# A change to a kernel

A Trainium2 kernel in Tile. Each change is traced through the code before it is run; then its result is given, and at the end why.

## The inputs

From the reference program:

~~~python
kernel_name = 'mk_conv_seq_d2_conv_nchw256_82dc86'
~~~

The reference program's inputs, by name, type and shape:

~~~text
x: float32 [2, 256, 64, 64]
L0_conv_conv_w: float32 [64, 256, 3, 3]
L0_conv_conv_b: float32 [64]
L0_conv_bn_gamma: float32 [64]
L0_conv_bn_beta: float32 [64]
L0_conv_bn_mean: float32 [64]
L0_conv_bn_var: float32 [64]
L0_conv_prelu_w: float32 [1]
L1_conv_g_w: float32 [128, 256]
L1_conv_g_b: float32 [128]
L1_conv_theta_w: float32 [128, 256]
L1_conv_theta_b: float32 [128]
L1_conv_phi_w: float32 [128, 256]
L1_conv_phi_b: float32 [128]
L1_conv_wf_w: float32 [1, 256]
L1_conv_wf_b: float32 [1]
L1_conv_wz_w: float32 [256, 128]
L1_conv_wz_b: float32 [256]
L1_conv_bn_gamma: float32 [256]
L1_conv_bn_beta: float32 [256]
L1_conv_bn_mean: float32 [256]
L1_conv_bn_var: float32 [256]
~~~

## The kernel

This version passes the check below. Parts that the changes do not touch are left out, as marked.

~~~python
from contextlib import ExitStack
import concourse.bass as bass
from concourse import mybir
from concourse.bass import ds, ts
from concourse.masks import make_identity
from concourse._compat import with_exitstack
F32 = mybir.dt.float32
BF16 = mybir.dt.bfloat16
I32 = mybir.dt.int32
U32 = mybir.dt.uint32
I16 = mybir.dt.int16
AF = mybir.ActivationFunctionType
ALU = mybir.AluOpType
AX = mybir.AxisListType
PSUM = bass.MemoryType.PSUM
DRAM = bass.MemoryType.DRAM
P = 128
HW = 64
N = HW * HW
CB = 512
NCB = N // CB
NT = N // P
CT = 2
CR = 64
CI = 128
G = 2
EPS = 1e-5
HALVINGS = 26
KB = 4
UN = 2 * CB
NU = N // UN
TINY = 2.0**-60
STEEP = 2.0**40
SLACK = 2.0**-8
SLACK_REL = 2.0**-14
CG = CI + 3
CS = 2 * CI + 1
TH = 16
NR = 16
AHEAD = 0.7
HH = HW // 2
PARTS = [(0, 17), (17, 33), (33, 49), (49, 64)]
def both_layers(tc, a, out):
    nc = tc.nc
    with ExitStack() as keep:
        flag = keep.enter_context(tc.tile_pool(name="flag", bufs=1))
        rows_i = flag.tile([1, 1], I32, name="rows_i")
        sparse_path(tc, a, out, rows_i)
        n = nc.values_load(
            rows_i[0:1, 0:1],
            min_val=0,
            max_val=1 << 16,
            skip_runtime_bounds_check_because="a count of rows",
        )
        with tc.If(n > 0):
            dense_path(
                tc, a["x"], a["conv_w"], a["vec0"], a["g_wt"], a["g_b"], a["theta_w"], a["phi_w"],
                a["vec_ci"], a["wz_wt"], a["vec1"], out,
            )
class Beside:
    def __init__(self):
        self.pieces, self.flows, self.now = [], [], 0.0
        self.busy = {"D": 0.0, "A": 0.0}
# ... lines 64 to 92 stand in the diff
        self.now += dt
        while self.pieces and self.pieces[0][0] <= self.now:
            self.pieces.pop(0)[1]()
        while self.go():
            pass
    def rest(self):
        while self.pieces:
            self.pieces.pop(0)[1]()
    def end(self):
        self.rest()
        while self.flows:
            if not self.go():
                self.now += 0.5
@with_exitstack
def sparse_path(ctx: ExitStack, tc, a, out, rows_i):
    nc = tc.nc
    x = a["x"]
    B = x.shape[0]
    const = ctx.enter_context(tc.tile_pool(name="const", bufs=1))
    xpool = ctx.enter_context(tc.tile_pool(name="xpool", bufs=1))
    one = ctx.enter_context(tc.tile_pool(name="one", bufs=1))
    room = ctx.enter_context(tc.tile_pool(name="room", bufs=1))
    work = ctx.enter_context(tc.tile_pool(name="work", bufs=2))
    small = ctx.enter_context(tc.tile_pool(name="small", bufs=1))
    dram = ctx.enter_context(tc.tile_pool(name="dram", bufs=1, space=DRAM))
    ps_sim = ctx.enter_context(tc.tile_pool(name="ps_sim", bufs=3, space=PSUM))
    ps_av = ctx.enter_context(tc.tile_pool(name="ps_av", bufs=2, space=PSUM))
    ctx.enter_context(tc.manual_schedule())
    wu = one.tile([P, CT * 15, CR], F32, name="wu", tag="wu")
    w_sb = wu[:, 0 : CT * 9].rearrange("p (k t) o -> p k t o", k=CT)
    for kc in range(CT):
        nc.scalar.dma_start(out=w_sb[:, kc], in_=a["conv_w"][ts(kc, P)])
    v0 = const.tile([P, 6], F32, name="v0")
    nc.scalar.dma_start(out=v0, in_=a["vec0"])
    xbs = one.tile([P, B, KB, CT * P], F32, name="xbs", tag="xb")
    xs = []
    for b in range(B):
        x_sb = xpool.tile([P, CT, N], F32, name=f"x_{b}")
        xv = x[b].rearrange("(k p) n -> p k n", p=P)
        for r0, r1 in PARTS:
            for kc in range(CT):
                cols = ds(r0 * HW, (r1 - r0) * HW)
                nc.sync.dma_start(out=x_sb[:, kc, cols], in_=xv[:, kc, cols])
        xs.append(x_sb)
    v1 = const.tile([P, 5, CT], F32, name="v1")
    nc.sync.dma_start(out=v1, in_=a["vec1"])
    vci = const.tile([P, 5], F32, name="vci")
    nc.sync.dma_start(out=vci, in_=a["vec_ci"])
    gw_sb = const.tile([P, CT, CG], F32, name="gw_sb")
    nc.sync.dma_start(out=gw_sb[:, :, 0:CI], in_=a["g_wt"].rearrange("(k p) o -> p k o", p=P))
    gb_sb = const.tile([P, CG], F32, name="gb_sb")
    nc.sync.dma_start(out=gb_sb[:, 0:CI], in_=a["g_b"].to_broadcast((P, CI)))
    wz_sb = const.tile([P, CT * P], F32, name="wz_sb")
    nc.sync.dma_start(out=wz_sb, in_=a["wz_wt"])
    tp = room.tile([P, 3, CT * P], F32, name="tp", tag="S6")
# ... lines 148 to 152 left out
    wb = tp[:, 2].rearrange("p (d o) -> p d o", d=2)
    wc = small.tile([P, CT, CI], F32, name="wc", tag="wc")
    def weights():
# ... lines 156 to 162 left out
        for d in range(2):
            nc.vector.tensor_copy(wb[:, d], vci[:, 2 + d : 3 + d].to_broadcast([P, CI]))
        for kc in range(CT):
            nc.vector.tensor_copy(wc[:, kc], b1[:, kc : kc + 1].to_broadcast([P, CI]))
# ... lines 167 to 185 left out
    us = wu[:, CT * 9 :].rearrange("p (d k y) o -> p d k y o", d=2, k=CT)
# ... lines 187 to 196 left out
    def combine(b, vs, part, engine, edge, between=lambda: None):
        r0, r1 = PARTS[part]
        xe = xs[b].rearrange("p k (h w d) -> p k h w d", w=HH, d=2)[:, :, r0:r1]
        x0, x1 = xe[:, :, :, :, 0], xe[:, :, :, :, 1]
        v = [t[:, :, r0:r1] for t in vs]
        for kc in range(CT):
            engine.tensor_tensor(
# ... lines 204 to 206 left out
        for kc in range(CT):
            engine.tensor_tensor(
# ... lines 209 to 212 left out
        for kc in range(CT):
            engine.tensor_tensor(out=v[1][:, kc], in0=x0[:, kc], in1=x1[:, kc], op=ALU.add)
        for kc in range(CT):
            engine.tensor_tensor(out=v[2][:, kc], in0=x1[:, kc], in1=x0[:, kc], op=ALU.subtract)
    def pairs(b):
        return [room.tile([P, CT, HW, HH], F32, name=f"v{j}_{b}", tag=f"S{j}") for j in range(4)]
    def conv(b, vs, beside, ahead):
        e = room.tile([P, NCB, CB], F32, name=f"e_{b}", tag=f"S{4 + b}")
        R = CB // HW
        for jp in range(NCB // 2):
            ahead(jp)
            ps = ps_sim.tile([P, 4, R * HH], F32, name=f"cv_{b}_{jp}", tag="sim")
            for j in (0, 3, 1, 2):
                for i, (dy, kc) in enumerate((dy, kc) for dy in (1, 0, 2) for kc in range(CT)):
                    for h in range(2):
                        r = R * (2 * jp + h)
                        r0, r1 = max(r, 1 - dy), min(r + R, HW + 1 - dy)
                        nc.tensor.matmul(
                            ps[ts(h, CR), j, (r0 - r) * HH : (r1 - r) * HH],
                            lhsT=taps(j, kc, dy),
                            rhs=vs[j][:, kc, r0 + dy - 1 : r1 + dy - 1],
# ... lines 234 to 240 left out
            y = work.tile([P, R * HH, 2], F32, name=f"y_{b}_{jp}", tag="wb")
            nc.vector.scalar_tensor_tensor(y[:, :, 0], ps[:, 0], s0, c[:, 0], ALU.mult, ALU.add)
            nc.vector.scalar_tensor_tensor(y[:, :, 1], ps[:, 3], ns0, c[:, 0], ALU.mult, ALU.add)
# ... lines 244 to 247 left out
            nc.vector.tensor_scalar(t, y, 0.0, prelu, ALU.min, ALU.mult)
# ... lines 249 to 252 left out
    def thresholds(b, e, beside):
        et = dram.tile([N, CR], F32, name=f"et_{b}")
# ... lines 255 to 267 left out
            sq = work.tile([P, 2, 4, CR], F32, name=f"sq_{b}_{jp}", tag="wb")
# ... lines 269 to 272 left out
        nc.vector.tensor_scalar(thr, d, 1.0 - SLACK_REL, -1.0 - SLACK, ALU.mult, ALU.add)
        nthr = small.tile([P, NT], F32, name=f"nthr_{b}", tag="nthr", bufs=2)
        nc.vector.tensor_scalar_mul(nthr, thr, -1.0)
        lim = small.tile([P, NT], F32, name=f"lim_{b}", tag="lim", bufs=2)
        nc.vector.tensor_scalar(lim, d, 1.5 * SLACK_REL, 1.0 + 1.5 * SLACK, ALU.mult, ALU.add)
        return et, thr, nthr, lim
# ... lines 279 to 283 left out
    def survey(b, e, thr, nthr, lim, beside):
        over = small.tile([P, NT // 2, NU], F32, name=f"over_{b}", tag="over")
        m8 = one.tile([P, NT // 2, NU * 8], F32, name=f"top_{b}", tag="top")
        for i in range(0, NT, 2):
            for q in range(NU):
# ... lines 289 to 303 left out
        nc.vector.tensor_tensor(tot, tot, lim.rearrange(two, d=2)[:, :, 0], ALU.is_le)
        nc.vector.tensor_scalar(flag[:, :, 0], tot, -1.0, 1.0, ALU.mult, ALU.add)
        nc.vector.tensor_tensor(
            m8, m8, thr.rearrange(two, d=2)[:, :, 1:2].to_broadcast([P, NT // 2, NU * 8]), ALU.is_gt
# ... lines 308 to 312 left out
    def listed(b, et, flag, got, beside, where):
        d = {}
        def counts():
            pp = ps_av.tile([P, 3, P], F32, name=f"pp_{b}", tag="av")
# ... lines 317 to 320 left out
            nc.vector.tensor_tensor_scan(run, onesq[:, 0:NT], pp[:, 1, 0:NT], 0.0, ALU.mult, ALU.add)
            nc.vector.tensor_scalar(left[:, b, 0:1], run[:, NT - 1 : NT], float(KB * P), None, ALU.is_gt)
# ... lines 323 to 326 left out
            nc.vector.tensor_scalar(keep, pp[0:NT, 2], -1.0, 2.0, ALU.mult, ALU.add)
# ... lines 328 to 332 left out
            nc.vector.scalar_tensor_tensor(lo, hi, -float(P), pos, ALU.mult, ALU.add)
            off = small.tile([P, NT], F32, name=f"off_{b}", tag="off")
            nc.vector.tensor_scalar(off, flag, -float(2 * N), float(2 * N), ALU.mult, ALU.add)
            nc.vector.tensor_add(lo, lo, off)
            om = room.tile([P, 2, N], BF16, name=f"om_{b}", tag="S6")
            ohl = om[:, 0].rearrange("p (t q) -> p t q", q=P)
            nc.vector.tensor_tensor(
                ohl,
                iota[:, None, :].to_broadcast([P, NT, P]),
                lo[:, :, None].to_broadcast([P, NT, P]),
# ... lines 343 to 345 left out
            nc.vector.tensor_tensor(
                ohh,
                iota[:, None, 0:KB].to_broadcast([P, NT, KB]),
                hi[:, :, None].to_broadcast([P, NT, KB]),
# ... lines 350 to 352 left out
            nc.vector.tensor_mul(val[:, :, 0], ohh, iota[:, 0:NT, None].to_broadcast([P, NT, KB]))
            nc.vector.tensor_scalar(val[:, :, 1], ohh, lane, None, ALU.mult)
            nc.vector.tensor_copy(val[:, :, 2], ohh)
            d.update(ohl=ohl, val=val, keep=keep, mask=om[:, 1])
        def keeping():
            kd = dram.tile([1, N], BF16, name=f"kd_{b}")
            nc.sync.dma_start(out=kd.rearrange("o (t p) -> (o t) p", p=P), in_=d["keep"])
            mask = d["mask"]
            nc.sync.dma_start(out=mask, in_=kd.to_broadcast((P, N)))
            got["mask"] = mask
        def numbers():
            ohl, val = d["ohl"], d["val"]
            pj = ps_av.tile([P, 3, KB], F32, name=f"pj_{b}", tag="av")
# ... lines 366 to 370 left out
            nc.vector.scalar_tensor_tensor(row, lst[:, 0], float(P), lst[:, 1], ALU.mult, ALU.add)
            idx = small.tile([P, KB], U32, name=f"idx_{b}", tag="idx")
            nc.vector.tensor_copy(idx, row)
            xb = xbs[:, b]
            eb = work.tile([P, KB, 2, CR], F32, name=f"eb_{b}", tag="wb")
# ... lines 376 to 378 left out
            for k in range(KB):
                at = bass.IndirectOffsetOnAxis(ap=idx[:, k : k + 1], axis=0)
                nc.gpsimd.indirect_dma_start(
                    out=xb[:, k],
# ... lines 383 to 385 left out
                    element_offset=b * N * CT * P,
                )
            d.update(lst=lst, xb=xb, eb=eb)
            keeping()
        def columns():
            xb, eb = d["xb"], d["eb"]
            nc.scalar.copy(eb[:, :, 1], eb[:, :, 0])
            pe = ps_av.tile([P, KB, P], F32, name=f"pe_{b}", tag="av")
            for k in range(KB):
                nc.tensor.transpose(pe[:, k], eb[:, k].rearrange("p d c -> p (d c)"), ident)
            ec = one.tile([P, KB, P], F32, name=f"ec_{b}", tag="ec")
            nc.scalar.copy(ec, pe)
            for k in range(KB):
                nc.scalar.mul(xb[:, k], xb[:, k], d["lst"][:, 2, k : k + 1])
            got.update(xb=xb, ec=ec)
# ... lines 401 to 403 left out
    def doubled(b, got, beside, at, gap):
        def part(ct, q):
            held = small.tile([P, 1], F32, name=f"held_{b}_{ct}_{q}", tag="held")
            nc.gpsimd.tensor_copy(held, beside.mark)
            xq = xs[b][:, ct, ts(q, UN)]
            nc.gpsimd.tensor_tensor(out=xq, in0=xq, in1=got["mask"][:, ts(q, UN)], op=ALU.mult)
        for q in range(NU):
            for ct in range(CT):
                beside.add(at + (CT * q + ct) * gap, lambda ct=ct, q=q: part(ct, q))
    def rows(b, e, got, beside, pace):
        mq = one.tile([P, KB, NU * 8], F32, name=f"mq_{b}", tag="mq")
        m8 = small.tile([P, KB, 8], F32, name=f"m8_{b}", tag="m8")
        zs = [room.tile([P, N], F32, name=f"z_{b}_{k}", tag=f"S{k}") for k in range(KB)]
        got.update(zs=zs)
        nbs = {}
        def one_unit(k, q):
            ps = unit(b, e, f"rw{k}", lambda h: got["ec"][ts(h, CR), k], q)
            nc.scalar.copy(zs[k][:, ts(q, UN)], ps)
            nc.vector.max(mq[:, k, ts(q, 8)], zs[k][:, ts(q, UN)])
        def threshold(k):
# ... lines 424 to 426 left out
            cs = small.tile([P, 8], F32, name=f"cs_{b}_{k}", tag="cs", bufs=2)
            nc.vector.tensor_tensor_scan(cs, onesq[:, 0:8], z8, -1.0, ALU.mult, ALU.add)
            nc.vector.tensor_mul(cs, cs, invk)
            tau = small.tile([P, 1], F32, name=f"tau_{b}_{k}", tag="tau", bufs=2)
            nc.vector.tensor_reduce(tau, cs, AX.X, ALU.max)
            nc.vector.tensor_tensor(left[:, b, 1 + k : 2 + k], z8[:, 7:8], tau, ALU.is_gt)
            nb = small.tile([P, 1], F32, name=f"nb_{b}_{k}", tag="nb", bufs=4)
            nc.vector.scalar_tensor_tensor(nb, tau, -1.0, m8[:, k, 0:1], ALU.mult, ALU.subtract)
            nbs[k] = nb
        def relu(k, q):
            z = zs[k][:, ts(q, UN)]
            if q % 2 == 0:
                nc.scalar.activation(z, z, AF.Relu, bias=nbs[k])
            else:
                nc.vector.tensor_scalar(z, z, nbs[k], 0.0, ALU.add, ALU.max)
        for k in range(KB):
            for q in range(NU):
                beside.add((k * NU + q) * pace, lambda k=k, q=q: one_unit(k, q))
            beside.add((k + 1) * NU * pace, lambda k=k: threshold(k))
            for q in range(NU):
                beside.add(((k + 1) * NU + q) * pace + 0.3, lambda k=k, q=q: relu(k, q))
    def attend(b, got, beside):
        xb, zs = got["xb"], got["zs"]
        for j in range(NCB):
            ps = ps_sim.tile([P, CT, CB], F32, name=f"av_{b}_{j}", tag="sim")
            for ct in range(CT):
                for k in range(KB):
                    nc.tensor.matmul(
                        ps[:, ct],
                        lhsT=xb[:, k, ts(ct, P)],
                        rhs=zs[k][:, ts(j, CB)],
                        start=(k == 0),
                        stop=(k == KB - 1),
                    )
                    beside.step(0.9)
            for ct in range(CT):
                dst = xs[b][:, ct, ts(j, CB)]
                nc.vector.scalar_tensor_tensor(dst, ps[:, ct], b1[:, ct : ct + 1], dst, ALU.add, ALU.add)
            beside.use("D", 1.4)
            beside.mark = dst[:, 0:1]
    def project(b, ga, m0, m1):
        ps = ps_av.tile([P, 3, CG], F32, name=f"g_{b}_{m0}", tag="av")
        for m in range(m0, m1):
            for kc in range(CT):
                nc.tensor.matmul(
                    ps[:, m - m0],
                    lhsT=xs[b][:, kc, ts(m, P)],
                    rhs=gw_sb[:, kc, :],
                    start=(kc == 0),
                    stop=(kc == CT - 1),
                )
# ... lines 478 to 501 stand in the diff
            nc.sync.dma_start(out=ov[:, ct, cols], in_=xc)
    class Ranked:
        def __init__(self, b, ga, R, at):
# ... lines 505 to 511 stand in the diff
            bs = ga[:, 0:R, CI]
            nc.vector.tensor_mul(t[:, 0], bs, bs)
            nc.vector.tensor_scalar(t[:, 0], t[:, 0], TINY * TINY, 2.0 * TINY, ALU.is_lt, ALU.mult)
            nc.vector.tensor_add(t[:, 0], t[:, 0], bs)
            for d, bits in ((1, 3), (2, 1), (3, 2)):
                nc.vector.tensor_scalar(
                    t[:, d].bitcast(I32), t[:, 0].bitcast(I32), -4, bits, ALU.bitwise_and, ALU.bitwise_or
                )
            nc.vector.tensor_copy(self.key, t[:, 3])
            self.bound = small.tile([P, 2, R], F32, name=f"bound_{b}", tag=f"bound{b}")
            nc.vector.tensor_tensor(self.bound[:, 0], t[:, 1], t[:, 2], ALU.min)
            nc.vector.tensor_tensor(self.bound[:, 1], t[:, 1], t[:, 2], ALU.max)
            nc.vector.tensor_scalar_mul(self.bound, self.bound, -STEEP)
            self.kb = self.at("kb", [P, R * P], F32)
            spread(f"k{b}", self.key, self.kb, 0, R)
            self.junk = self.at("junk", [P, 2, R * P], BF16)
            self.cnt = small.tile([P, R, 3], F32, name=f"cnt_{b}", tag=f"cnt{b}")
            nc.vector.memset(self.cnt[:, 0, 0:1], 0.0)
            self.rank = small.tile([P, R], U32, name=f"rank_{b}", tag=f"rank{b}")
            self.sg = dram.tile([R * P, CI + 2], F32, name=f"sg_{b}")
            self.tb = dram.tile([R * P + 1, CS], F32, name=f"tb_{b}")
            zero = work.tile([1, CS], F32, name=f"zero_{b}", tag="wb")
            nc.gpsimd.memset(zero, 0.0)
            nc.sync.dma_start(out=self.tb[0:1], in_=zero)
            self.a = small.tile([P, 2, NT], F32, name=f"a_{b}", tag=f"a{b}")
        def turn(self):
            nc.vector.tensor_copy(self.a[:, 0], self.ga[:, :, CI + 2])
            nc.vector.tensor_scalar_mul(self.a[:, 1], self.a[:, 0], -1.0)
        def above(self, t, on_act):
            kb, cnt = self.kb, self.cnt
            n = self.R * P
            for d, (c0, c1) in enumerate(((0, t * P), (t * P, n))):
                if c0 == c1:
                    continue
                if on_act:
                    nc.scalar.activation(
                        self.junk[:, 0, c0:c1], kb[:, c0:c1], AF.Sign, scale=STEEP,
                        bias=self.bound[:, d, t : t + 1], accum_out=cnt[:, t, d : d + 1],
                    )
                else:
                    nc.vector.tensor_scalar(
                        self.junk[:, 1, c0:c1], kb[:, c0:c1], self.key[:, t : t + 1], None,
                        (ALU.is_ge, ALU.is_gt)[d], ALU.add, accum_out=cnt[:, t, d : d + 1],
                    )
        def place(self, t, on_act):
            b, cnt = self.b, self.cnt
            nc.vector.scalar_tensor_tensor(
                self.junk[:, 1, ts(t, P)], self.kb[:, ts(t, P)], self.key[:, t : t + 1], low,
                ALU.is_equal, ALU.mult, accum_out=cnt[:, t, 2:3],
            )
            rk = small.tile([P, 1], F32, name=f"rk_{b}_{t}", tag="rk", bufs=2)
            nc.vector.tensor_add(rk, cnt[:, t, 0:1], cnt[:, t, 1:2])
            if on_act:
                nc.vector.tensor_scalar(rk, rk, 0.5, 0.5 * self.R * P, ALU.mult, ALU.add)
            nc.vector.tensor_tensor(self.rank[:, t : t + 1], rk, cnt[:, t, 2:3], ALU.add)
            nc.gpsimd.indirect_dma_start(
                out=self.sg,
                out_offset=bass.IndirectOffsetOnAxis(ap=self.rank[:, t : t + 1], axis=0),
                in_=self.ga[:, t, 0 : CI + 2],
                in_offset=None,
            )
        def load(self):
            b, R = self.b, self.R
            sv = self.sg.rearrange("(p t) c -> p t c", p=P)
            self.tab = [self.at(f"tab{h}", [P, TH, CS], F32) for h in range(R // TH)]
            for h in range(R // TH):
                nc.sync.dma_start(out=self.tab[h][:, :, 0 : CI + 2], in_=sv[:, ts(h, TH)])
            self.nxt = small.tile([P, 1], F32, name=f"nxt_{b}", tag="nxt")
            nc.vector.memset(self.nxt, -3.0e38)
            nc.sync.dma_start(out=self.nxt[0 : P - 1], in_=sv[1:P, 0, CI + 1 : CI + 2])
        def products(self, h):
            b, R, tab = self.b, self.R, self.tab[h]
            if h == 0:
                self.kr = small.tile([P, R + 2], F32, name=f"kr_{b}", tag=f"kr{b}")
                nc.vector.memset(self.kr[:, R : R + 1], 1.0)
                nc.vector.tensor_scalar_mul(self.kr[:, R + 1 : R + 2], lane, float(R))
            nc.vector.tensor_copy(self.kr[:, ts(h, TH)], tab[:, :, CI + 1])
            nc.vector.tensor_mul(
                tab[:, :, CI + 1 : CS], tab[:, :, 0:CI], tab[:, :, CI : CI + 1].to_broadcast([P, TH, CI])
            )
        def sums(self, t0, t1):
            at = lambda t: self.tab[t // TH][:, t % TH]
            for t in range(max(1, t0), t1):
                nc.vector.tensor_add(at(t), at(t), at(t - 1))
        def before(self):
            self.po = ps_av.tile([P, CB], F32, name=f"po_{self.b}", tag="av")
            nc.tensor.matmul(self.po[:, 0:CS], lhsT=tri, rhs=self.tab[-1][:, TH - 1], start=True, stop=True)
        def raised(self, h):
            tv = self.tb[1 : self.R * P + 1].rearrange("(p t) c -> p t c", p=P)
            nc.vector.tensor_add(
                self.tab[h], self.tab[h], self.po[:, None, 0:CS].to_broadcast([P, TH, CS])
            )
            nc.sync.dma_start(out=tv[:, ts(h, TH)], in_=self.tab[h])
        def limits(self):
            self.lim = small.tile([P, 2], F32, name=f"lims_{self.b}", tag=f"lims{self.b}")
            nc.vector.tensor_scalar_mul(self.lim[:, 0:1], self.kr[:, 0:1], -1.0)
# ... lines 608 to 618 stand in the diff
            for t in range(4):
                nc.tensor.matmul(self.pk[:, t], lhsT=self.oh[:, ts(t, P)], rhs=self.kr, start=True, stop=True)
        def counts(self, i):
            b, R, pk = self.b, self.R, self.pk
            above = small.tile([P, 4, R], F32, name=f"above_{b}_{i}", tag="ohh")
            na = self.a[:, 1, ts(i, 4), None].to_broadcast([P, 4, R])
            nc.vector.tensor_tensor(above, pk[:, :, 0:R], na, ALU.is_gt)
            kf = small.tile([P, 4], F32, name=f"kf_{b}_{i}", tag="kf", bufs=2)
            nc.vector.tensor_reduce(kf, above, AX.X, ALU.add)
            nc.vector.tensor_mul(kf, kf, pk[:, :, R])
            nc.vector.tensor_tensor(self.k[:, ts(i, 4)], kf, pk[:, :, R + 1], ALU.add)
        def fetch(self, t):
            if t == 0:
                self.r = self.at("r", [P, TH, CS], F32)
            nc.gpsimd.indirect_dma_start(
                out=self.r[:, t % TH],
                out_offset=None,
                in_=self.tb,
                in_offset=bass.IndirectOffsetOnAxis(ap=self.k[:, t : t + 1], axis=0),
            )
        def taken(self, i, rest=None):
            b, r, mine = self.b, self.r, range(4 * i, 4 * i + 4)
            yield 0.0, "D", 1.1
            for t in mine:
                rt = r[:, t % TH]
# ... lines 644 to 650 stand in the diff
            for t in mine:
                if t + TH < NT:
                    self.fetch(t + TH)
            ps = ps.rearrange("p t c -> p (t c)")
            def scaled(yT):
                if rest is None:
                    nc.scalar.activation(yT, ps, AF.Identity, scale=1.0 / N)
                else:
# ... lines 659 to 665 stand in the diff
                    break
# ... lines 667 to 679 stand in the diff
            self.load()
            yield 8.0, "D", 2.4
            self.products(0)
            for h in range(1, R // TH):
                yield 0.0, "D", 2.4
# ... lines 685 to 704 stand in the diff
            for t in range(TH):
# ... lines 706 to 720 stand in the diff
        for q in range(NU):
            py = ps_sim.tile([P, UN], F32, name=f"py_{q}", tag="sim")
            for m in range(NR, NT):
                nc.scalar.activation(
                    f[:, m % 4, :], ab[:, ts(q, UN)], AF.Relu, bias=ga[:, m, CI : CI + 1]
                )
                for h in range(2):
                    nc.tensor.matmul(
                        py[:, ts(h, CB)],
                        lhsT=ga[:, m, 0:CI],
                        rhs=f[:, m % 4, ts(h, CB)],
                        start=(m == NR),
                        stop=(m == NT - 1),
                    )
                beside.step(1.75, A=1.16)
            beside.use("A", 1.1)
            nc.scalar.activation(rest()[:, ts(q, UN)], py, AF.Identity, scale=1.0 / N)
    def on_dve(out, x, f):
        nc.vector.tensor_scalar_mul(out, x, f)
    def on_pool(out, x, f):
        nc.gpsimd.tensor_scalar_mul(out, x, f)
    got = [{}, {}]
    beside = Beside()
    v = pairs(0)
    combine(0, v, 0, nc.vector, on_dve, tap_sums)
    s0 = const.tile([P, 1], F32, name="s0")
    b0 = const.tile([P, 1], F32, name="b0")
    nc.vector.tensor_scalar_add(s0, v0[:, 4:5], EPS)
    nc.scalar.activation(s0, s0, AF.Sqrt)
    nc.vector.reciprocal(s0, s0)
    nc.vector.tensor_mul(s0, s0, v0[:, 1:2])
    nc.vector.tensor_sub(b0, v0[:, 0:1], v0[:, 3:4])
    nc.vector.tensor_mul(b0, b0, s0)
    nc.vector.tensor_add(b0, b0, v0[:, 2:3])
    ns0 = const.tile([P, 1], F32, name="ns0")
    nc.vector.tensor_scalar_mul(ns0, s0, -1.0)
    prelu = v0[:, 5:6]
    combine(0, v, 1, nc.vector, on_dve)
    ident = const.tile([P, P], F32, name="ident")
    make_identity(nc, ident)
    onesq = const.tile([P, P], F32, name="onesq")
    nc.vector.memset(onesq, 1.0)
    tri = const.tile([P, P], F32, name="tri")
    nc.gpsimd.affine_select(
        out=tri, in_=onesq, pattern=[[1, P]], compare_op=ALU.is_gt, fill=0.0, base=0, channel_multiplier=-1
    )
    def counted(name, n, by_partition):
        t = const.tile([P, n], I32, name=f"{name}_i")
        nc.gpsimd.iota(t, pattern=[[0 if by_partition else 1, n]], base=0, channel_multiplier=int(by_partition))
        return t
    def as_f32(name, t, n):
        f = const.tile([P, n], F32, name=name)
        nc.vector.tensor_copy(f, t[:, 0:n])
        return f
    un_i = counted("un", P, False)
    iota = as_f32("iota", un_i, P)
    lane = as_f32("lane", counted("lane", 1, True), 1)
    low = const.tile([P, P], F32, name="low")
    nc.gpsimd.affine_select(
        out=low, in_=onesq, pattern=[[-1, P]], compare_op=ALU.is_gt, fill=0.0, base=0, channel_multiplier=1
    )
    invk = const.tile([P, 8], F32, name="invk")
    for k in range(8):
        nc.vector.memset(invk[:, k : k + 1], 1.0 / (k + 1))
    left = const.tile([P, B, 1 + KB], F32, name="left")
    last = len(PARTS) - 1
    e0 = conv(0, v, beside, lambda jp: combine(0, v, jp + 1, nc.vector, on_dve) if 0 < jp < last else None)
    beside.rest()
    v = pairs(1)
    t0 = thresholds(0, e0, beside)
    nc.gpsimd.tensor_copy(small.tile([P, 1], F32, name="held", tag="held"), t0[3][:, 0:1])
    for part in range(len(PARTS)):
        combine(1, v, part, nc.gpsimd, on_pool)
    beside.add(30.0, weights)
    beside.add(40.0, weight_products)
    beside.add(50.0, weight_biases)
    flag = survey(0, e0, *t0[1:], beside)
    listed(0, t0[0], flag, got[0], beside, 3.0)
    e1 = conv(1, v, beside, lambda jp: None)
    beside.rest()
    rows(0, e0, got[0], beside, 3.6)
    doubled(0, got[0], beside, 25.0, 8.0)
    t1 = thresholds(1, e1, beside)
    flag = survey(1, e1, *t1[1:], beside)
    beside.rest()
    listed(1, t1[0], flag, got[1], beside, 3.0)
    doubled(1, got[1], beside, 28.0, 6.0)
    attend(0, got[0], beside)
# ... lines 809 to 816 stand in the diff
            tag = rooms[b][name]
            return (room if tag[0] == "S" else one).tile(shape, dtype, name=f"{name}_{b}", tag=tag)
        return tile
    ga0 = room.tile([P, NT, CG], F32, name="ga_0", tag="S6")
    r0 = Ranked(0, ga0, NT, at(0))
    for m in range(0, NT, 3):
# ... lines 823 to 850 stand in the diff
        project(1, ga1, m, min(m + 3, NT))
# ... lines 852 to 870 stand in the diff
        pf, lhsT=onesq[:, 0:1], rhs=left.rearrange("p b k -> p (b k)"), start=True, stop=True
    )
    rows_f = small.tile([1, 1], F32, name="rows_f", tag="rows")
    nc.vector.tensor_reduce(rows_f, pf, AX.X, ALU.add)
    nc.vector.tensor_copy(rows_i, rows_f)
@with_exitstack
def dense_path(
    ctx: ExitStack,
    tc,
    x: bass.AP,
    conv_w: bass.AP,
    vec0: bass.AP,
    g_wt: bass.AP,
    g_b: bass.AP,
    theta_w: bass.AP,
    phi_w: bass.AP,
    vec_ci: bass.AP,
    wz_wt: bass.AP,
    vec1: bass.AP,
    out: bass.AP,
):
    nc = tc.nc
    B = x.shape[0]
    const = ctx.enter_context(tc.tile_pool(name="const", bufs=1))
    xpool = ctx.enter_context(tc.tile_pool(name="xpool", bufs=2))
    one = ctx.enter_context(tc.tile_pool(name="one", bufs=1))
    big = ctx.enter_context(tc.tile_pool(name="big", bufs=4))
    work = ctx.enter_context(tc.tile_pool(name="work", bufs=2))
    small = ctx.enter_context(tc.tile_pool(name="small", bufs=3))
    ps_sim = ctx.enter_context(tc.tile_pool(name="ps_sim", bufs=2, space=PSUM))
    ps_av = ctx.enter_context(tc.tile_pool(name="ps_av", bufs=3, space=PSUM))
    ps_fl = ctx.enter_context(tc.tile_pool(name="ps_fl", bufs=1, space=PSUM))
    w_sb = const.tile([P, CT, 9, 2, CR], F32, name="w_sb")
    for kc in range(CT):
        for d in range(2):
            nc.gpsimd.dma_start(out=w_sb[:, kc, :, d, :], in_=conv_w[ts(kc, P)])
    v0 = const.tile([P, 6], F32, name="v0")
    nc.scalar.dma_start(out=v0, in_=vec0)
    v1 = const.tile([P, 5, CT], F32, name="v1")
    nc.scalar.dma_start(out=v1, in_=vec1)
    vci = const.tile([P, 5], F32, name="vci")
    nc.scalar.dma_start(out=vci, in_=vec_ci)
    gw_sb = const.tile([P, CT, CI + 1], F32, name="gw_sb")
    nc.gpsimd.dma_start(out=gw_sb[:, :, 0:CI], in_=g_wt.rearrange("(k p) o -> p k o", p=P))
    gb_sb = const.tile([P, CI + 1], F32, name="gb_sb")
    nc.gpsimd.dma_start(out=gb_sb[:, 0:CI], in_=g_b.to_broadcast((P, CI)))
    th_sb = const.tile([P, CT * P], F32, name="th_sb")
    nc.gpsimd.dma_start(out=th_sb, in_=theta_w)
    ph_sb = const.tile([P, CT * P], F32, name="ph_sb")
    nc.gpsimd.dma_start(out=ph_sb, in_=phi_w)
    wz_sb = const.tile([P, CT * P], F32, name="wz_sb")
    nc.gpsimd.dma_start(out=wz_sb, in_=wz_wt)
    xs = []
    for b in range(B):
        x_sb = xpool.tile([P, CT, N], F32, name=f"x_{b}", tag="x")
        xv = x[b].rearrange("(k p) n -> p k n", p=P)
        for q in range(4):
            for kc in range(CT):
                nc.sync.dma_start(out=x_sb[:, kc, ts(q, N // 4)], in_=xv[:, kc, ts(q, N // 4)])
        xs.append(x_sb)
# ... lines 931 to 957 left out
    nc.vector.tensor_copy(wtb, vci[:, 2:3].to_broadcast([P, CI]))
    wpb = const.tile([P, CI], F32, name="wpb")
    nc.vector.tensor_copy(wpb, vci[:, 3:4].to_broadcast([P, CI]))
    wa = const.tile([P, CT, P], F32, name="wa")
    for kc in range(CT):
        pw = ps_av.tile([P, CB], F32, name=f"pw_{kc}", tag="av")
        nc.tensor.matmul(pw[:, 0:P], lhsT=th_sb[:, ts(kc, P)], rhs=wtb, start=True, stop=True)
        nc.vector.tensor_copy(wa[:, kc, :], pw[:, 0:P])
        pp = ps_av.tile([P, CB], F32, name=f"pp_{kc}", tag="av")
# ... lines 967 to 972 left out
    def conv(b):
        x4 = xs[b].rearrange("p k (h w) -> p k h w", w=HW)
        e = one.tile([P, N], F32, name=f"e_{b}", tag="e")
        R = CB // HW
        taps = [(1, 1)] + [(dy, dx) for dy in range(3) for dx in range(3) if (dy, dx) != (1, 1)]
        for j in range(NCB):
            ps = ps_av.tile([P, CB], F32, name=f"cv_{b}_{j}", tag="av")
            p3 = ps.rearrange("p (h w) -> p h w", w=HW)
            steps = [(kc, dy, dx) for dy, dx in taps for kc in range(CT)]
            for i, (kc, dy, dx) in enumerate(steps):
                r0, r1 = max(R * j, 1 - dy), min(R * j + R, HW + 1 - dy)
                c0, c1 = max(0, 1 - dx), min(HW, HW + 1 - dx)
                nc.tensor.matmul(
                    p3[:, r0 - R * j : r1 - R * j, c0:c1],
                    lhsT=w_sb[:, kc, 3 * dy + dx].rearrange("p d o -> p (d o)"),
                    rhs=x4[:, kc, r0 + dy - 1 : r1 + dy - 1, c0 + dx - 1 : c1 + dx - 1],
# ... lines 989 to 993 left out
            t = work.tile([P, CB], F32, name=f"t_{b}_{j}", tag="wb")
            nc.vector.tensor_scalar(t, y, 0.0, prelu, ALU.min, ALU.mult)
            nc.vector.scalar_tensor_tensor(e[:, ts(j, CB)], y, 0.0, t, ALU.max, ALU.add)
        return e
    def transposed(b):
        xT = one.tile([P, NT, CT * P], F32, name=f"xT_{b}", tag="xT")
        for i in range(0, NT, 2):
            ps = ps_av.tile([P, 2, CT, P], F32, name=f"tr_{b}_{i}", tag="av")
# ... lines 1002 to 1009 left out
    def similarity(b, e, i, copy):
        s = big.tile([P, N], F32, name=f"s_{b}_{i}", tag="big")
        for q in range(N // (2 * CB)):
# ... lines 1013 to 1023 left out
    def threshold(b, g, z, m8):
# ... lines 1025 to 1028 left out
        for t in range(G):
            nc.vector.tensor_tensor_scan(cs[:, t, :], ones, z8[:, t, :], -1.0, ALU.mult, ALU.add)
# ... lines 1031 to 1036 left out
        nc.vector.tensor_tensor(more, z8[:, :, 7], tau, ALU.is_gt)
# ... lines 1038 to 1052 left out
    def search(b, g, z, ntau):
        lo = small.tile([P, G], F32, name=f"lo_{b}_{g}", tag="lo", bufs=1)
        hi = small.tile([P, G], F32, name=f"hi_{b}_{g}", tag="hi", bufs=1)
        ja = big.tile([P, N], F32, name=f"ja_{b}_{g}", tag="big")
        jb = big.tile([P, N], F32, name=f"jb_{b}_{g}", tag="big")
        nc.vector.memset(lo, -1.0)
        nc.vector.memset(hi, 0.0)
        def tangent(at, root, f, tag):
# ... lines 1061 to 1063 left out
            for t in range(G):
# ... lines 1065 to 1067 left out
                nc.vector.tensor_scalar(
                    jb, z[t], at[:, t : t + 1], None, ALU.is_gt, ALU.add, accum_out=cnt[:, t : t + 1]
                )
            nc.vector.reciprocal(cnt, cnt)
            nc.vector.scalar_tensor_tensor(root, f, 1.0, cnt, ALU.subtract, ALU.mult)
# ... lines 1073 to 1076 left out
        with tc.For_i(0, HALVINGS, 1):
# ... lines 1078 to 1081 left out
            nc.vector.tensor_scalar(f, f, 1.0, 4.0, ALU.is_ge, ALU.mult)
# ... lines 1083 to 1086 left out
    def attend(b, xT, g, p, steps):
        for c in steps:
            ct, j = c % CT, c // CT
            ps = ps_av.tile([P, CB], F32, name=f"av_{b}_{g}_{c}", tag="av")
# ... lines 1091 to 1098 left out
            dst = xs[b][:, ct, ts(j, CB)]
            nc.vector.tensor_add(dst, ps, dst)
    def layer0(b):
# ... lines 1102 to 1104 left out
        for g in range(NT // G + 1):
            if last is not None:
# ... lines 1107 to 1109 left out
            if g < NT // G:
# ... lines 1111 to 1113 left out
                for t in range(G):
                    copy = nc.vector.tensor_copy if t == 0 else nc.scalar.copy
                    new.append(similarity(b, e, g * G + t, copy))
                    if last is not None:
# ... lines 1118 to 1122 left out
                if last is not None:
# ... lines 1124 to 1128 left out
    def layer1(b):
        x_sb = xs[b]
        ov = out[b].rearrange("(k p) n -> p k n", p=P)
        ga = one.tile([P, NT, CI + 1], F32, name=f"ga_{b}", tag="xT")
        ab = one.tile([P, N], F32, name=f"ab_{b}", tag="e")
        for j in range(NCB):
            ps = ps_av.tile([P, CB], F32, name=f"a_{b}_{j}", tag="av")
# ... lines 1136 to 1139 left out
            nc.scalar.copy(ab[:, ts(j, CB)], ps)
        for m in range(NT):
            ps = ps_av.tile([P, CB], F32, name=f"g_{b}_{m}", tag="av")
# ... lines 1143 to 1150 left out
            nc.vector.tensor_add(ga[:, m, :], ps[:, 0 : CI + 1], gb_sb)
        QB = 2 * CB
        for q in range(N // QB):
            py = ps_sim.tile([P, QB], F32, name=f"py_{b}_{q}", tag="sim")
            for m in range(NT):
                if m % 4 == 0:
                    f = big.tile([P, 4, QB], F32, name=f"f_{b}_{q}_{m}", tag="big")
                bm = ga[:, m, CI : CI + 1]
                if m % 2 == 0:
                    nc.scalar.activation(f[:, m % 4, :], ab[:, ts(q, QB)], AF.Relu, bias=bm)
                else:
                    nc.vector.tensor_scalar(f[:, m % 4, :], ab[:, ts(q, QB)], bm, 0.0, ALU.add, ALU.max)
                for h in range(2):
                    nc.tensor.matmul(
                        py[:, ts(h, CB)],
                        lhsT=ga[:, m, 0:CI],
# ... lines 1167 to 1170 left out
            for h in range(2):
                yT = work.tile([P, CB], F32, name=f"yT_{b}_{q}_{h}", tag="wa")
                nc.scalar.activation(yT, py[:, ts(h, CB)], AF.Identity, scale=1.0 / N)
                for ct in range(CT):
                    pz = ps_av.tile([P, CB], F32, name=f"pz_{b}_{q}_{h}_{ct}", tag="av")
                    nc.tensor.matmul(pz, lhsT=wz_sb[:, ts(ct, P)], rhs=yT, start=True, stop=True)
                    w = work.tile([P, CB], F32, name=f"w_{b}_{q}_{h}_{ct}", tag="wb")
# ... lines 1178 to 1223 left out
~~~

## The check

Each version is built for the chip and then run in the instruction-level simulator with its race detector on. The run must end, and the outputs must be finite and agree with the reference within bounds. A version can fail by a data race, a semaphore race, a deadlock, NaN or inf, wrong values, a read of memory that it has not written, or a refusal by the build. The simulator fills memory that was never written with NaN and refuses most reads of bytes that still belong to an earlier tile. Tile gives a tile its slot at its first write; tiles of one tag take their slots in the order in which the code first writes them, while other ready work may be reordered; a deadlock over slots is found when the kernel is built.

## Change 1, to the kernel above

~~~diff
--- before.py
+++ after.py
@@ -64,29 +64,30 @@
     def add(self, at, piece):
         self.pieces.append((at + self.now, piece))
         self.pieces.sort(key=lambda p: p[0])
-    def flow(self, pieces, first=False):
+    def flow(self, pieces, rank, after=None):
         delay, engine, cost = next(pieces)
-        self.flows.insert(0 if first else len(self.flows), [pieces, self.now + delay, engine, cost])
+        self.flows.append([rank, pieces, self.ended(after) + delay, engine, cost])
+        self.flows.sort(key=lambda f: f[0])
+    def ended(self, engine):
+        return max(self.now, self.busy.get(engine, 0.0))
     def use(self, engine, cost):
         if engine == "P":
             self.now += cost
         elif engine:
             self.busy[engine] = max(self.busy[engine], self.now - AHEAD) + cost
-    def go(self, patient=True):
-        moved = False
-        for f in list(self.flows):
-            pieces, ready, engine, cost = f
-            if patient and (ready > self.now or (engine in self.busy and self.busy[engine] > self.now + AHEAD)):
+    def go(self):
+        for f in self.flows:
+            rank, pieces, ready, engine, cost = f
+            if ready > self.now or self.busy.get(engine, 0.0) > self.now + AHEAD:
                 continue
             self.use(engine, cost)
             try:
-                delay, f[2], f[3] = next(pieces)
-                f[1] = self.now + delay
+                delay, f[3], f[4] = next(pieces)
+                f[2] = self.ended(engine) + delay
             except StopIteration:
                 self.flows.remove(f)
-            moved = True
-            break
-        return moved
+            return True
+        return False
     def step(self, dt, **used):
         for engine, cost in used.items():
             self.use(engine, cost)
@@ -478,24 +479,27 @@
         nc.vector.tensor_add(
             ga[:, m0:m1], ps[:, 0 : m1 - m0], gb_sb[:, None, :].to_broadcast([P, m1 - m0, CG])
         )
-    def spread(name, column, dst, t0, nt):
+    def as_row(name, column, t0, nt):
         pt = ps_av.tile([P, P], F32, name=f"pt_{name}_{t0}", tag="av")
         nc.tensor.transpose(pt[0:nt], column[:, t0 : t0 + nt], ident)
         row = work.tile([NT, P], F32, name=f"row_{name}_{t0}", tag="wb")
         nc.scalar.copy(row[0:nt], pt[0:nt])
         rd = dram.tile([1, nt * P], F32, name=f"rd_{name}_{t0}")
         nc.sync.dma_start(out=rd.rearrange("o (t p) -> (o t) p", p=P), in_=row[0:nt])
+        return rd
+    def spread(name, column, dst, t0, nt):
+        rd = as_row(name, column, t0, nt)
         nc.sync.dma_start(out=dst[:, ds(t0 * P, nt * P)], in_=rd.to_broadcast((P, nt * P)))
     def finish(b, cols, scaled, engine):
         ov = out[b].rearrange("(k p) n -> p k n", p=P)
-        yield 1.0, engine, 0.7
+        yield 0.3, engine, 0.7
         yT = work.tile([P, CB], F32, name=f"yT_{b}_{cols.start}", tag="wa")
         scaled(yT)
-        yield 1.6, "P", 1.8
+        yield 0.3, "P", 1.8
         pz = ps_sim.tile([P, CT, CB], F32, name=f"pz_{b}_{cols.start}", tag="sim")
         for ct in range(CT):
             nc.tensor.matmul(pz[:, ct], lhsT=wz_sb[:, ts(ct, P)], rhs=yT, start=True, stop=True)
-        yield 0.5, "D", 1.4
+        yield 0.4, "D", 1.4
         for ct in range(CT):
             xc = xs[b][:, ct, cols]
             nc.vector.scalar_tensor_tensor(xc, pz[:, ct], s1[:, ct : ct + 1], xc, ALU.mult, ALU.add)
@@ -505,7 +509,7 @@
             self.b, self.ga, self.R, self.at = b, ga, R, at
             self.key = ga[:, 0:R, CI + 1]
             self.next = self.placed = self.found = 0
-            self.placed_first = False
+            self.rank_of = (10, 0)[b]
         def keys(self):
             b, R, ga = self.b, self.R, self.ga
             t = small.tile([P, 4, R], F32, name=f"keys_{b}", tag=f"keys{b}")
@@ -608,11 +612,10 @@
             nc.vector.tensor_scalar_mul(self.lim[:, 1:2], self.nxt, -1.0)
             self.k = small.tile([P, NT], U32, name=f"k_{self.b}", tag=f"k{self.b}")
         def segments(self, i, ab):
+            a = ab(i)
             self.oh = work.tile([P, CB], F32, name=f"oh_{self.b}_{i}", tag="wb")
-            nc.vector.tensor_scalar(self.oh, ab[:, ts(i, CB)], self.lim[:, 0:1], None, ALU.is_gt)
-            nc.vector.scalar_tensor_tensor(
-                self.oh, ab[:, ts(i, CB)], self.lim[:, 1:2], self.oh, ALU.is_le, ALU.mult
-            )
+            nc.vector.tensor_scalar(self.oh, a, self.lim[:, 0:1], None, ALU.is_gt)
+            nc.vector.scalar_tensor_tensor(self.oh, a, self.lim[:, 1:2], self.oh, ALU.is_le, ALU.mult)
         def places(self, i):
             b, R = self.b, self.R
             self.pk = ps_av.tile([P, 4, R + 2], F32, name=f"pk_{b}_{i}", tag="av")
@@ -644,7 +647,7 @@
                 nc.vector.scalar_tensor_tensor(
                     rt[:, 0:CI], rt[:, 0:CI], self.a[:, 0, t : t + 1], rt[:, CI + 1 : CS], ALU.mult, ALU.add
                 )
-            yield 1.3, "P", 0.8
+            yield 0.3, "P", 0.8
             ps = ps_av.tile([P, 4, P], F32, name=f"yr_{b}_{i}", tag="av")
             for t in mine:
                 nc.tensor.transpose(ps[:, t % 4], r[:, t % TH, 0:CI], ident)
@@ -659,7 +662,7 @@
                     nc.vector.scalar_tensor_tensor(yT, ps, 1.0 / N, rest(i), ALU.mult, ALU.add)
             yield from finish(b, ds(i * CB, CB), scaled, "A" if rest is None else "D")
         def ranks(self, beside, engine, after):
-            on_act, n = engine == "A", self.R / NT
+            on_act, n, b = engine == "A", self.R / NT, self.b
             while self.next < self.R:
                 yield 0.0, engine, (4.0 if on_act else 4.7) * n
                 if self.next == self.R:
@@ -667,13 +670,13 @@
                 t = self.next
                 self.next += 1
                 self.above(t, on_act)
-                beside.flow(self.placing(t, on_act, (4.5 if on_act else 0.5) * n, beside, after), first=True)
-        def placing(self, t, on_act, delay, beside, after):
-            yield delay, "D", 0.7
+                beside.flow(self.placing(t, on_act, beside, after), -1 - b, engine)
+        def placing(self, t, on_act, beside, after):
+            yield 0.3, "D", 0.7
             self.place(t, on_act)
             self.placed += 1
             if self.placed == self.R:
-                beside.flow(after(), first=True)
+                beside.flow(after(), self.rank_of, "D")
         def chain(self, beside, ab, rest=None):
             R, b = self.R, self.b
             yield 0.0, None, 0.0
@@ -685,20 +688,17 @@
                 self.products(h)
             yield 0.0, "D", 0.3
             self.limits()
-            if self.placed_first:
-                beside.flow(self.finding(beside, ab), first=True)
             for i in range(R // 4):
                 yield 0.0, "D", 1.7
                 self.sums(4 * i, 4 * i + 4)
-            yield 0.5, "P", 0.5
+            yield 0.3, "P", 0.5
             self.before()
-            yield 0.0, "D", 0.0
+            yield 0.3, "D", 4.5
             self.raised(0)
             for h in range(1, R // TH):
                 yield 0.0, "D", 4.5
                 self.raised(h)
-            if not self.placed_first:
-                beside.flow(self.finding(beside, ab), first=True)
+            beside.flow(self.finding(beside, ab), self.rank_of, "D")
             yield 8.0, None, 0.0
             while self.found < NT // 4:
                 yield 1.0, None, 0.0
@@ -706,15 +706,15 @@
                 self.fetch(t)
             yield 6.5, None, 0.0
             for i in range(NT // 4):
-                beside.flow(self.taken(i, rest))
+                beside.flow(self.taken(i, rest), self.rank_of)
                 yield 4.3, None, 0.0
         def finding(self, beside, ab):
             for i in range(NT // 4):
                 yield 0.0, "D", 1.2
                 self.segments(i, ab)
-                yield 1.3, "P", 0.8
+                yield 0.3, "P", 0.8
                 self.places(i)
-                yield 1.0, "D", 0.9
+                yield 0.3, "D", 0.9
                 self.counts(i)
                 self.found += 1
     def by_pairs(ab, ga, f, rest, beside):
@@ -809,8 +809,8 @@
     beside.rest()
     rows(1, e1, got[1], beside, 1.6)
     rooms = [
-        {"kb": "S4", "tab0": "S4", "tab1": "S6", "r": "S3", "junk": "S5"},
-        {"kb": "wu", "tab0": "S4", "r": "S6", "junk": "xb"},
+        {"kb": "S4", "tab0": "S4", "tab1": "S6", "r": "S4", "junk": "S5"},
+        {"kb": "wu", "tab0": "S3", "r": "S3", "junk": "xb"},
     ]
     def at(b):
         def tile(name, shape, dtype):
@@ -823,28 +823,35 @@
         beside.step(2.4)
         project(0, ga0, m, min(m + 3, NT))
     beside.rest()
-    ab = [None, None]
-    def spread_a(b, ga, tag, tiles):
-        if ab[b] is None:
-            ab[b] = room.tile([P, N], F32, name=f"ab_{b}", tag=tag)
-        spread(f"a{b}", ga[:, :, CI + 2], ab[b], *tiles)
+    ab1 = []
+    def spread_a(ga, tiles):
+        if not ab1:
+            ab1.append(room.tile([P, N], F32, name="ab_1", tag="S1"))
+        spread("a1", ga[:, :, CI + 2], ab1[0], *tiles)
+    rows0, blocks0 = [], {}
+    def block0(i):
+        for j in range(i, min(i + 2, NT // 4)):
+            if j not in blocks0:
+                blocks0[j] = one.tile([P, CB], F32, name=f"ab_0_{j}", tag=("ec", "top")[j % 2])
+                nc.sync.dma_start(out=blocks0[j], in_=rows0[0][:, ts(j, CB)].to_broadcast((P, CB)))
+        return blocks0[i]
     def sorting0():
         yield 0.0, "D", 1.5
         r0.keys()
         r0.turn()
-        yield 9.0, None, 0.0
+        yield 8.0, None, 0.0
         for engine in "AD":
-            beside.flow(r0.ranks(beside, engine, lambda: r0.chain(beside, ab[0])))
+            beside.flow(r0.ranks(beside, engine, lambda: r0.chain(beside, block0)), -1)
     def sorting1():
-        yield 0.0, "D", 0.2
-        r1.turn()
-        yield 6.0, None, 0.0
+        yield 8.0, None, 0.0
         for engine in "AD":
-            beside.flow(r1.ranks(beside, engine, lambda: r1.chain(beside, ab[1], lambda i: rest()[:, ts(i, CB)])))
-    beside.flow(sorting0())
+            beside.flow(r1.ranks(beside, engine, lambda: r1.chain(beside, lambda i: ab1[0][:, ts(i, CB)], lambda i: rest()[:, ts(i, CB)])), 1)
+    beside.flow(sorting0(), 10)
     beside.step(0.0)
     attend(1, got[1], beside)
-    spread_a(0, ga0, "S3", (0, NT))
+    rows0.append(as_row("a0", ga0[:, :, CI + 2], 0, NT))
+    for j in range(2):
+        block0(j)
     ga1 = room.tile([P, NT, CG], F32, name="ga_1", tag="S0")
     r1 = Ranked(1, ga1, NR, at(1))
     for m in range(0, NT, 3):
@@ -852,19 +859,20 @@
         beside.step(2.6, D=0.55)
         for i in range(1, NU):
             if 8 * i <= m < 8 * i + 3:
-                spread_a(1, ga1, "S1", (8 * (i - 1), 8))
+                spread_a(ga1, (8 * (i - 1), 8))
         if NR + 2 <= m < NR + 5:
             beside.use("D", 1.3)
             r1.keys()
-    spread_a(1, ga1, "S1", (8 * (NU - 1), 8))
-    beside.flow(sorting1())
+            beside.flow(sorting1(), 0)
+    spread_a(ga1, (8 * (NU - 1), 8))
+    r1.turn()
     f = room.tile([P, 4, UN], F32, name="f", tag="S2")
     rests = []
     def rest():
         if not rests:
             rests.append(room.tile([P, N], F32, name="rest", tag="S5"))
         return rests[0]
-    by_pairs(ab[1], ga1, f, rest, beside)
+    by_pairs(ab1[0], ga1, f, rest, beside)
     beside.end()
     pf = ps_av.tile([1, B * (1 + KB)], F32, name="pf", tag="av")
     nc.tensor.matmul(
~~~

### Trace

1. The diff in order.
- `flow`/`go`: flows carry a rank and sort on it. The next readiness becomes `self.ended(engine) + delay`.
- `as_row` is split from `spread` (tags "av", "wb", a DRAM row). The `finish` delays shrink.
- `Ranked`: `rank_of = (10, 0)[b]`. `segments` takes `ab(i)`. `placing` gets rank `-1 - b`; the chain gets `rank_of`.
- `chain`: `finding` now always follows `raised`.
- `rooms`: r_0 moves S3 to S4, tab0_1 S4 to S3, r_1 S6 to S3.
- ab_0 becomes 512-column blocks on tags "ec" and "top" of `one`.
- `sorting1` starts inside the projection loop; `r1.turn()` moves after the last `spread_a`.

2. Sizes. r and tab0 are 16·257·4 = 16448 B. S3 held r_0 and S4 held tab0 before, so neither slot grows. A block is 512·4 = 2048 B; ec is 4·128·4 = 2048 B and top is 16·32·4 = 2048 B. No growth.

3. Are the ab_0 blocks overwritten early? `block0(0)` and `block0(1)` create blocks 0, 1 before the chain. `segments(1)` calls `block0(1)`, which makes block 2 on "ec" after `segments(0)` issued its reads of block 0. `segments(4)` makes block 5 on "top" after block 3 was read. `segments(7)` makes nothing. Closed by `a = ab(i)` coming once per `segments`, in order.

4. S4 for b=0: kb_0, tab0_0, r_0. The last access to tab0_0 is the store in `raised(0)`; r_0 is first written by `fetch(0)`, later in the same generator. S3: z_1_3 is last read in `attend(1)`, then tab0_1, then r_1 in chain order. Both close.

5. `r1.turn()` fills `self.a`, read by `counts` and `taken` of r1. Those follow the chain of r1, which needs all 16 placings. The first r1 rank comes 8.0 after the m = 18 step, when only four 2.6 steps of the loop remain. It closes.

6. The clock decides the emission order, so it is run by hand. Time 0 is the `beside.step(0.0)`. D becomes 0.8, so `sorting0` is ready at 8.8 and fires at 9.0. Two r0 rank flows (A 4.0, D 4.7) enter at -1, ahead of their placings, also -1 but inserted later. In `attend(1)` steps are 0.9 and D takes 1.4 every 7.2. A is granted at 9.0, 12.6, 17.1 ... 57.6: 13 ranks. D is granted at 9.0, 13.5, 19.8, 25.2, 31.5, 37.8, 43.2, 49.5, 55.8: 9 ranks. Placings get in only when D is within `AHEAD` and the D rank is not yet ready: about 2 or 3. So 22 ranks are issued and about 20 placings wait. None completes r0, so `as_row("a0", ...)` still reads ga_0 before tab1_0 takes S6.

7. Projection, 11 steps of 2.6 (to 86.2): A grants at 62.8, 68.0, 73.2, 78.4, 83.6; D at 62.8, 68.0, 75.8, 83.6. The last r0 rank is at 87.95. D then stands near 92.65 with about 30 placings of 0.7 pending. `sorting1`, queued at 75.8, releases r1's rank flows (rank 1, costs 2.0 and 2.35) at 86.2.

8. In `by_pairs` (steps 1.75, A=1.16) r0's placings drain until about 115.95, with 3 A ranks of r1 slipped in. The tile `rest` on S5 is first written at about 114.2, close to r0's last `place`, which uses junk_0 in S5. Is that a cycle? ScalarE would wait for a VectorE instruction whose own inputs were issued earlier, so VectorE can still reach it. Not by itself a cycle.

9. At 115.95 the last r0 `place` starts chain 0 at rank 10: `self.load()` runs, writing nxt_0 (`tag="nxt"`, pool `small`, `bufs=1`). It then yields `8.0, "D", 2.4`, ready at 123.95. It still needs D grants for `products(0)`, `products(1)` and `limits()`, and only `limits` reads `self.nxt` (`tensor_scalar_mul(self.lim[:, 1:2], self.nxt, -1.0)`).

10. Competition for D after 115.95 is r1 placings (-2) and r1 ranks (1), both ahead of 10.
- 115.95: D rank, D to 118.1.
- 119.45: placing, D rank, to 121.8.
- 122.95: two placings, D rank, to 126.0.
- 124.7: D 126.0 > 125.4, chain 0 refused.
- 126.45: placing, rank, to 129.05. 128.2: refused.
- 129.95: two placings, rank, to 133.0. 131.7: refused.
- 133.45: to 136.05. 135.2: refused.
- 136.95: to 140.0. 138.7: refused. 140.45: two placings to 141.4, refused.
- 142.2 and 143.95: ranks 15 and 16, to 146.2. 145.7: a placing, to 146.9.
- 147.45: the 16th r1 placing makes `self.placed == self.R`.

Chain 1 enters at rank 0 with a `None` first yield, so its `self.load()` is emitted at once. Chain 0 has had none of its three grants. A slip of one step might give it `products(0)`, but not all three.

11. What does `load()` of r1 do? It creates nxt_1 on the same tag and issues `nc.vector.memset(self.nxt, -3.0e38)`. With one buffer, nxt_1 needs nxt_0 released, and that release depends on the read in r0's `limits()`, emitted later on VectorE. VectorE is strict FIFO by the Trainium skill's PSUM page, and `tc.manual_schedule()` keeps its instructions in the written order, so the memset waits on an instruction behind it. That is a cycle over a slot, found at build.

12. Could the old code meet it? There `sorting1` began after the projection, and placings, then r0's chain, were inserted first, so `limits` kept its place ahead of r1. The rank 10 against 0 and the early `sorting1` reverse that order.

13. Remaining places. `finding` after `raised` keeps `k` complete before `fetch`, guarded by `self.found < NT // 4`. junk_1 on "xb" follows the last xbs read in `attend(1)`.

14. Weighing: memory sizes, S3/S4 sharing and the ab_0 blocks close. The S5 overlap is tight but acyclic. The "nxt" slot is the fault: chain 1's `load` falls between chain 0's `load` and `limits`. The forecast is a slot deadlock; the residual doubt is the hand-run clock.

Verdict before the run: it deadlocks (chance of passing: 23 in 100).

### Result

The version deadlocked.

~~~text
DeadlockException: Deadlock detected!
Tile ab_0_2_2914 (needed by I-2915, InstDMACopy from kernel.py::836) is waiting for a slot of tag 'ec' of pool 'one' (bufs=1); all of that tag's slots are held by ab_0_0_2910.
Tile row_k1_0_3015 (needed by I-3016, InstTensorCopy from kernel.py::486) is waiting for a slot of tag 'wb' of pool 'work' (bufs=2); all of that tag's slots are held by row_a1_0_2958, row_a1_8_2995.
Tile g_1_27_3055 (needed by I-3056, InstMatmult from kernel.py::472) is waiting for a slot of tag 'av' of pool 'ps_av' (bufs=2); all of that tag's slots are held by pt_a1_16_3048, pt_k1_0_3013.
If the tiles on a line above must be live at the same time, raise bufs= for their tag or give some of them another tag.
  line 1228, in kernel: with tile.TileContext(nc) as tc:
~~~

## Trying a fix

`block0(i)` makes blocks i and i+1. In `for j in range(2)`, `block0(0)` makes `ab_0_0` and `ab_0_1`; `block0(1)` then makes `ab_0_2` on "ec", whose only buffer `ab_0_0` holds. Step 3 misses this call. The reader of `ab_0_0`, `segments(0)`, comes later, and I-2915 stops the sync queue. Behind it the stores of `row_a1_0` and `row_a1_8` hold "wb", so `row_k1_0` and then `g_1_27` wait; `pt_k1_0` and `pt_a1_16` keep "av" full. The added loop set this off. A repair must prefetch only two blocks; `segments` makes the rest after their readers. The same slip stands at `tag="nxt"`: steps 10 and 11 put `nxt_1` before the read of `nxt_0` in `limits`. Reordering would undo the ranks, so each batch gets its own tag.

~~~diff
--- before.py
+++ after.py
@@ -581,5 +581,5 @@
             for h in range(R // TH):
                 nc.sync.dma_start(out=self.tab[h][:, :, 0 : CI + 2], in_=sv[:, ts(h, TH)])
-            self.nxt = small.tile([P, 1], F32, name=f"nxt_{b}", tag="nxt")
+            self.nxt = small.tile([P, 1], F32, name=f"nxt_{b}", tag=f"nxt{b}")
             nc.vector.memset(self.nxt, -3.0e38)
             nc.sync.dma_start(out=self.nxt[0 : P - 1], in_=sv[1:P, 0, CI + 1 : CI + 2])
@@ -851,6 +851,5 @@
     attend(1, got[1], beside)
     rows0.append(as_row("a0", ga0[:, :, CI + 2], 0, NT))
-    for j in range(2):
-        block0(j)
+    block0(0)
     ga1 = room.tile([P, NT, CG], F32, name="ga_1", tag="S0")
     r1 = Ranked(1, ga1, NR, at(1))
~~~

With `block0(0)` alone, block 2 is first made in `segments(1)`, after both reads of block 0, and each later block follows its predecessor's reads on the same tag. The separate "nxt" tags remove the wait of chain 1 on chain 0's `limits` and add one 4-byte column plus padding. What may still show is a clash over "av", "wb" or S5, since chain 0 runs at the lower rank between chain 1's pieces. The clean two causes outweigh that doubt. Chance of passing: 72 in 100.

The patched version passed the check.

The pass confirms that the two edits suffice together; the version was not run on a chip. "Step 3 misses this call" is inexact: step 3 names `block0(1)`, and what it misses is that the call makes block 2. `block0(0)` cures the printed cycle; it gives up only the early load of block 2. "A repair must prefetch only two blocks" is too strong: a second buffer for "ec" would also free block 2, if the space allowed it. That `tag="nxt"` holds "the same slip" rests on a hand-run clock; no run tested the retag alone.

## Why change 1 failed

The deciding rule is Tile's: a tile's slot frees only after all the tile's accessors, here in a one-buffer tag (`("ec", "top")[j % 2]`).

The wait closes into a cycle because `segments(0)` needs `self.lim`, built from data that `load()` brings by later `nc.sync` DMAs. The load of block 2 thus waits for a reader that itself waits behind that load. That the load keeps its place in the queue under `tc.manual_schedule()` is inferred from the deadlock.

Before the change ab_0 was one full tile on "S3", written once by `spread`, with no block to recycle.

On a chip. The build stops while the instructions are being ordered, so no program exists and nothing reaches a chip.

The trace in hindsight. The outcome was reached by a wrong cause: step 11's "nxt" cycle, which the message never names. Step 3 decided the case and is false: "`block0(0)` and `block0(1)` create blocks 0, 1 before the chain" should be blocks 0, 1 and 2. Its "makes block 2 on "ec" after `segments(0)` issued its reads" is false too, as block 2 came before the chain. Step 14's "the ab_0 blocks close" and "The "nxt" slot is the fault" are therefore false for this result. Step 10's "so its `self.load()` is emitted at once" is false by its own numbers: the 16th placing raises D from 146.9 to 147.6, and `beside.flow(after(), self.rank_of, "D")` makes chain 1 ready only then, after 147.45. Whether "nxt" would also deadlock rests on the hand-run clock of steps 6 to 10. The patched version gives each batch its own tag there, so its pass settles neither that question nor the length of the S5 overlap in step 8; it shows only that S5 brings no deadlock there.

To carry over. When a change replaces one full tile by blocks that recycle one-slot tags through a prefetching helper, evaluate the helper's range for every warm-up call. Where a block reuses a slot before the old block's readers are emitted, check that those readers wait for nothing queued behind the new block's load.
